# A change to a kernel

A Trainium2 kernel in raw Bass. Each change is traced through the code before it is run; then its result is given, and at the end why.

## The inputs

From the reference program:

~~~python
kernel_name = 'mk_prb_d1_jaxref_r4_38b7f1'
~~~

The reference program's inputs, by name, type and shape:

~~~text
L0_attn_x: float32 [2, 2048, 256]
L0_attn_time_decay: float32 [256]
L0_attn_time_first: float32 [256]
L0_attn_key_w: float32 [256, 256]
L0_attn_value_w: float32 [256, 256]
L0_attn_recep_w: float32 [256, 256]
L0_attn_out_w: float32 [256, 256]
L0_ffn_gate_w: float32 [8, 256]
L0_ffn_gate_b: float32 [8]
L0_ffn_w1: float32 [8, 256, 256]
L0_ffn_b1: float32 [8, 256]
L0_ffn_w3: float32 [8, 256, 256]
L0_ffn_b3: float32 [8, 256]
L0_ffn_w2: float32 [8, 256, 256]
L0_ffn_b2: float32 [8, 256]
L0_ffn_ws1: float32 [512, 256]
L0_ffn_bs1: float32 [512]
L0_ffn_ws3: float32 [512, 256]
L0_ffn_bs3: float32 [512]
L0_ffn_ws2: float32 [256, 512]
L0_ffn_bs2: float32 [256]
~~~

## The kernel

This version passes the check below. Parts that the changes do not touch are left out, as marked.

~~~python
from contextlib import ExitStack
import concourse.bass as bass
from concourse import mybir
F32 = mybir.dt.float32
F32R = mybir.dt.float32r
BF16 = mybir.dt.bfloat16
I32 = mybir.dt.int32
ALU = mybir.AluOpType
ACT = mybir.ActivationFunctionType
AX_X = mybir.AxisListType.X
ds = bass.ds
P = 128
B, T, C = 2, 2048, 256
TOK = B * T
E, TOPK = 8, 2
FF, SF = 256, 512
KC = C // P
KS = SF // P
TIMES = 256
STEP = B * TIMES
NSTEP = T // TIMES
Q = STEP // P
NT = TOK // P
HALF = TIMES // P
WALL = 2 * FF + C
# ... lines 26 to 29 left out
PIECE = 128
NPIECE = T // PIECE
PAIRS = TOPK * NT
BATCH = 8
class At:
    def __init__(self, u, r, n):
        self.u, self.r, self.n = u, r, n
    def plus(self, d):
        q, r = divmod(self.r + d, self.n)
        return At(self.u + q if q else self.u, r, self.n)
    @property
    def i(self):
        return self.u * self.n + self.r
    def uses(self, bufs):
        assert self.n % bufs == 0
        return self.u * (self.n // bufs) + self.r // bufs
    def buf(self, bufs):
        return self.r % bufs
def at_least(eng, sem, value):
    if isinstance(value, int) and value <= 0:
        return
    eng.wait_ge(sem, value)
class Own:
    def __init__(self, eng, sem):
        self.eng, self.sem, self.n = eng, sem, 0
    def mark(self, ins):
        ins.then_inc(self.sem, 1)
# ... lines 57 to 62 left out
class OwnIn:
    def __init__(self, eng, sem, at, per, done=0):
        self.eng, self.sem, self.base, self.per, self.n = eng, sem, at.i * per + done, per, 0
    def mark(self, ins):
        ins.then_inc(self.sem, 1)
# ... lines 68 to 73 left out
    def close(self):
        assert self.n == self.per, (self.n, self.per)
def build(nc, x, decay, first, wvr, wo, gate_w, gate_b, w_all, b_all, ws13, bs1, bs3, ws2, bs2, out):
    xn_d = nc.dram_tensor("xn_rows", (TOK, C), F32, kind="Internal").ap()
    xT_d = nc.dram_tensor("xn_columns", (P, NSTEP, KC * STEP), F32, kind="Internal").ap()
# ... lines 79 to 112 stand in the diff
                        [[(col0[:].rearrange("p k n -> p (k n)"), xT_d[:, 0, :]),
                          (vec_b1[:], bs1)],
                         [(raw_vr[:], wvr.rearrange("(k p) n -> p k n", p=P)),
                          (vec_b3[:], bs3)],
                         [(raw_s13[:], ws13.rearrange("(k p) n -> p k n", p=P))],
                         [(raw_o[:], wo.rearrange("(k p) n -> p k n", p=P)),
                          (raw_s2[:], ws2.rearrange("(k p) n -> p k n", p=P)),
                          (row_b2[:], bs2.rearrange("(a n) -> a n", a=1).broadcast_to([P, C]))]])
# ... lines 121 to 127 stand in the diff
        def bank(name, shape):
# ... lines 129 to 141 stand in the diff
        std = [sb(f"std{b}", [P, Q], F32) for b in range(2)]
        rstd = [sb(f"rstd{b}", [P, Q], F32) for b in range(2)]
        gw = sb("gw", [P, KC, E], F32)
        gb = sb("gb", [E, 1], F32)
        gated = [sb(f"gated{b}", [P, STEP], F32) for b in range(2)]
        BR = E * WALL // P
# ... lines 148 to 154 left out
        before = sb("before", [P, P], BF16)
        lane_i = sb("lane_i", [P, P], I32)
        lane = sb("lane", [P, P], F32)
# ... lines 158 to 173 stand in the diff
        start = sb("start", [P, E], F32)
        last_b = sb("last_b", [P, E], BF16)
        tile_no = sb("tile_no", [P, TILES, E], BF16)
        exp_f = sb("exp_f", [P, TILES], F32)
        slot_f = sb("slot_f", [P, PAIRS], F32)
        part_i = sb("part_i", [P, 2, PAIRS], I32)
# ... lines 180 to 189 left out
        ps_T = [[bank(f"ps_T{b}{k}", [P, STEP]) for k in range(KC)] for b in range(2)]
        ps_L = [bank(f"ps_L{b}", [P, Q, P]) for b in range(2)]
        ps_G = [bank(f"ps_G{b}", [E, STEP]) for b in range(2)]
        ps_cnt = ps_T[0][0][:].rearrange("p (h n) -> p h n", h=2)
        ps_tok = ps_T[1][0][:, 0:2 * TILES].rearrange("p (h t) -> p h t", h=2)
# ... lines 195 to 201 stand in the diff
        s_stat = sem("s_stat")
        s_var = sem("s_var")
        s_go = sem("s_go")
        s_std = sem("s_std")
        s_xn = sem("s_xn")
        s_T = sem("s_T")
        s_xT = sem("s_xT")
# ... lines 209 to 214 left out
        s_bzero = sem("s_bzero")
# ... lines 216 to 230 left out
        xv = x.rearrange("b (i h p) c -> i p b h c", h=HALF, p=P)
        xnv = xn_d.rearrange("(b i h p) c -> i p b h c", b=B, h=HALF, p=P)
        wv = w_all.rearrange("e (k p) n -> (e k) p n", p=P)
        EARLY = NSTEP - 3
        w_parts = [w[:].rearrange("p e k n -> p (e k) n") for w in (w_hi, w_lo)]
        with nc.Block() as block:
# ... lines 237 to 291 stand in the diff
                sp.wait_ge(s_bias, 32)
            @block.gpsimd
            def _(pool):
# ... lines 295 to 304 left out
                nc.gpsimd.iota(base_i[:].rearrange("p (i b h) -> p i b h", b=B, h=HALF),
                               pattern=[[TIMES, NSTEP], [T, B], [P, HALF]], base=0,
                               channel_multiplier=0).then_inc(s_const, 1)
                nc.gpsimd.iota(row_i[:], pattern=[[0, 1]], base=0, channel_multiplier=1).then_inc(s_const, 1)
# ... lines 309 to 315 stand in the diff
            @block.scalar
            def _(act):
                def root(a):
                    act.wait_ge(s_var, a.i + 1)
                    nc.scalar.activation(std[a.buf(2)][:], var[a.buf(2)][:], ACT.Sqrt).then_inc(s_std, 1)
                def logit(a):
                    act.wait_ge(s_L, a.i + 1)
                    at_least(act, s_LT, a.i - 1)
                    nc.scalar.activation(gated[a.buf(2)][0:E, :], ps_G[a.buf(2)][:], ACT.Identity, bias=gb[:]
                                         ).then_inc(s_Lg, 1)
                def step(a, more=True, first=False):
                    if more:
                        root(a.plus(1))
                    act.wait_ge(s_T, a.i + 1)
                    at_least(act, s_Tout[a.buf(2)], a.uses(2) * 16)
                    at_least(act, s_L, a.i - 1)
                    nc.scalar.activation(xT[a.buf(2)][:, 0, :], ps_T[a.buf(2)][0][:], ACT.Copy)
                    nc.scalar.activation(xT[a.buf(2)][:, 1, :], ps_T[a.buf(2)][1][:], ACT.Copy
# ... lines 334 to 372 stand in the diff
                    pe.wait_ge(s_xn, a.i + 1)
                    at_least(pe, s_xT, a.i - 1)
                    for k in range(KC):
                        for q in range(Q):
                            mm = nc.tensor.transpose(ps_T[a.buf(2)][k][:, q * P:(q + 1) * P],
                                                     xn[a.buf(2)][:, q, k * P:(k + 1) * P], ident[:])
                    mm.then_inc(s_T, 1)
                def gate(a):
                    pe.wait_ge(s_xT, a.i + 1)
                    at_least(pe, s_Lg, a.i - 1)
                    for k in range(KC):
                        mm = nc.tensor.matmul(ps_G[a.buf(2)][:], gw[:, k, :], xT[a.buf(2)][:, k, :],
                                              start=(k == 0), stop=(k == KC - 1))
                    mm.then_inc(s_L, 1)
                def back(a):
                    pe.wait_ge(s_Lg, a.i + 1)
                    at_least(pe, s_Lc, a.i - 1)
                    for q in range(Q):
                        mm = nc.tensor.transpose(ps_L[a.buf(2)][:, q, :], gated[a.buf(2)][:, q * P:(q + 1) * P],
                                                 ident[:])
# ... lines 393 to 417 stand in the diff
                nc.tensor.matmul(ps_cnt[:, 1, :], ones[:], mask[:].rearrange("p e j -> p (e j)"),
                                 start=True, stop=True).then_inc(s_cnt, 1)
                for n in range(PAIRS // BATCH):
# ... lines 421 to 430 left out
            def _(dve):
# ... lines 432 to 439 left out
                nc.vector.tensor_copy(ones2[:], pick2[:])
                nc.vector.memset(keep[:], 1.0)
                nc.vector.tensor_copy(before[:], before_f[:]).then_inc(s_mask, 1)
                dve.wait_ge(s_mask, 1)
                nc.vector.memset(keep[:, :, 0:1], 0.0)
# ... lines 445 to 453 stand in the diff
                        ins = nc.vector.bn_aggr(mv[a.buf(2)][:, q, :], stats[a.buf(2)][:, q, :])
                    own.link(ins)
                    own.close()
                    at_least(dve, s_std, a.i - 1)
                    nc.vector.tensor_scalar(var[a.buf(2)][:], mv[a.buf(2)][:, :, 1], EPS, None, ALU.add
                                            ).then_inc(s_var, 1)
                def norm(a):
                    own = OwnIn(dve, s_dve, a, 1)
                    dve.wait_ge(s_std, a.i + 1)
                    own.link(nc.vector.reciprocal(rstd[a.buf(2)][:], std[a.buf(2)][:]))
                    own.close()
# ... lines 465 to 471 stand in the diff
                def take(a):
                    dve.wait_ge(s_LT, a.i + 1)
                    nc.vector.tensor_copy(logits[:, ds(a.i * Q, Q), :], ps_L[a.buf(2)][:, :, 0:E]).then_inc(s_Lc, 1)
                dve.wait_ge(s_small, 80)
# ... lines 476 to 504 stand in the diff
                    t = slice(first_step * Q, last_step * Q)
                    count = (last_step - first_step) * Q
                    def wide(ap):
                        return ap[:, :, None].broadcast_to([P, count, E])
# ... lines 509 to 517 left out
                    for k in range(TOPK):
# ... lines 519 to 524 left out
                        if k == 0:
                            own.link(nc.vector.scalar_tensor_tensor(out=work[:, t], in0=hot[0][:, t], scalar=-2.0,
                                                                    in1=score[:, t], op0=ALU.mult, op1=ALU.add))
                            cur = work
                    nc.vector.tensor_tensor(mask[:].rearrange("p e j -> p j e")[:, t], hot[0][:, t], hot[1][:, t],
                                            ALU.add).then_inc(s_mask, 1)
# ... lines 531 to 537 stand in the diff
                    hi, lo = (w[:, i, :] for w in w_parts)
                    nc.vector.tensor_tensor(lo, w_raw[i % NW], hi.bitcast(F32), ALU.subtract).then_inc(s_wlo, 1)
                split(0)
                split(1)
# ... lines 542 to 555 left out
                nc.vector.tensor_copy(last_b[:], last[:])
                own.link(nc.vector.tensor_tensor(start[:], last[:], ntile[:], ALU.subtract))
# ... lines 558 to 563 stand in the diff
                    own.link(nc.vector.tensor_reduce(slot_f[:, k * NT:(k + 1) * NT], work2[:], AX_X, ALU.add))
                own.link(nc.vector.tensor_scalar(slot_f[:], slot_f[:], 0.0, float(TILES * P - 1), ALU.max, ALU.min))
                own.link(nc.vector.tensor_copy(slots[:].rearrange("p k j -> p (k j)"), slot_f[:]))
                own.mark(nc.vector.tensor_scalar(part_i[:, 0, :], slots[:].rearrange("p k j -> p (k j)"), 7, None,
                                                 ALU.arith_shift_right))
# ... lines 569 to 575 stand in the diff
                        dve.wait_ge(s_hotk, n - 1)
                        dve.wait_ge(s_hotd, n - 1)
                    nc.vector.tensor_tensor(hot_tile[n % 2][:],
                                            part_b[:, 0, sl][:, None, :].broadcast_to([P, TILES, BATCH]),
# ... lines 580 to 596 left out
                    nc.vector.tensor_tensor(hot_tok[n % 2][:, 1], hot_tile[n % 2][:],
                                            base_b[:, tj:tj + BATCH][:, None, :].broadcast_to([P, TILES, BATCH]),
                                            ALU.mult).then_inc(s_hotd, 1)
                    for i in SPLIT_AFTER[n]:
                        split(i)
                dve.wait_ge(s_hotmm, PAIRS // BATCH)
                own.link(nc.vector.tensor_copy(tok_f[:], ps_tok[:, 0, :]))
                own.link(nc.vector.tensor_tensor(tok_f[:], ps_tok[:, 1, :], tok_f[:], ALU.add))
                nc.vector.tensor_scalar(tile_tok[:], tok_f[:], 0.0, float(TOK - 1), ALU.max, ALU.min
                                        ).then_inc(s_tok, 1)
def run_experts(nc, xn_d, y_d, y_stored, tab_d, vec_tf, vec_td, ident, tile_tok, tile_exp, w_hi, w_lo, bias_hl, ones2,
                cuts, loads):
    with ExitStack() as ctx:
        def sb(name, shape, dt):
            return ctx.enter_context(nc.sbuf_tensor(name, shape, dt))
        def bank(name, shape):
            return ctx.enter_context(nc.psum_tensor(name, shape, F32))
        def sem(name):
            return ctx.enter_context(nc.semaphore(name))
        NG = 4
        picked = [sb(f"picked{b}", [P, 1], I32) for b in range(NG)]
        xg = [sb(f"xg{b}", [P, C], F32) for b in range(NG)]
        x_hi = [sb(f"x_hi{b}", [P, KC, P], F32R) for b in range(2)]
        x_lo = [sb(f"x_lo{b}", [P, KC, P], F32R) for b in range(2)]
        act1 = [sb(f"act1{b}", [P, FF], F32) for b in range(2)]
        hid = [sb(f"hid{b}", [P, FF], F32) for b in range(2)]
        h_hi = [sb(f"h_hi{b}", [P, KC, P], F32R) for b in range(2)]
        h_lo = [sb(f"h_lo{b}", [P, KC, P], F32R) for b in range(2)]
        y = [sb(f"y{b}", [P, C], F32) for b in range(2)]
        s_p = sb("s_p", [P, KC, PIECE + 1], F32)
        s_b = sb("s_b", [P, KC, PIECE + 1], F32)
        grow = sb("grow", [P, KC], F32)
        zero = sb("zero", [P, 1], F32)
# ... lines 630 to 655 left out
        c_yc = sem("c_yc")
# ... lines 657 to 674 left out
        with nc.Block() as block:
            @block.sync
            def _(sp):
                def store(a):
                    sp.wait_ge(c_yc, a.i + 1)
                    sp.dma_start(y_d[ds(a.i * P, P), :], y[a.buf(2)][:]).then_inc(y_stored[a.buf(2)], 16)
# ... lines 681 to 702 left out
            def _(pool):
                def gather(a):
                    at_least(pool, c_tx, a.i - NG + 1)
                    nc.gpsimd.tensor_copy(picked[a.buf(NG)][:], tile_tok[:, ds(a.i, 1)]).then_inc(c_idx, 1)
# ... lines 707 to 727 left out
                def turn(v, first=False, count=4):
                    gather(At(v, 0, 4))
                    if not first:
                        factors(v - 2)
                    for r in range(1, count):
                        gather(At(v, r, 4))
                    denominator(v - 1)
# ... lines 735 to 742 left out
                for n, (raw, hi, lo) in enumerate(cuts):
                    pool.wait_ge(c_whi, n + 1)
                    nc.gpsimd.tensor_tensor(lo[:], raw[:], hi[:].bitcast(F32), ALU.subtract).then_inc(c_wlo, 1)
            @block.tensor
            def _(pe):
                def turn_x(a):
                    pe.wait_ge(c_gath[a.buf(NG)], (a.uses(NG) + 1) * 16)
# ... lines 750 to 754 left out
                def experts(u, first, last):
# ... lines 756 to 779 left out
                def down(a, e):
                    pe.wait_ge(c_hlo, a.i + 1)
                    at_least(pe, c_yc, a.i - 1)
                    three(ps_y[a.buf(2)][:], h_hi[a.buf(2)], h_lo[a.buf(2)], e, slice(2 * FF, WALL)).then_inc(c_y, 1)
                LAST = (TILES - 1) // 8
                COUNT = TILES - 8 * LAST
                NUMBERS = {0: (-1, 2), 1: (3, 3), 2: (4, 5), 4: (6, 7), 6: (8, 9)}
                def turn(u, first=False, last=False):
                    es = {}
                    count = COUNT if last else 8
                    for r in range(count):
                        a = At(u, r, 8)
                        if r in NUMBERS:
                            lo, hi = NUMBERS[r]
                            lo, hi = max(lo, 0) if first else lo, min(hi, count - 1) if last else hi
                            if lo <= hi:
                                es.update(experts(u, lo, hi))
                        turn_h(a)
                        if not last or r + 3 < count:
                            turn_x(a.plus(3))
                        if not first or r > 0:
                            down(a.plus(-1), es[r - 1])
                        if not last or r + 2 < count:
                            up(a.plus(2), es[r + 2])
                    if last:
                        down(At(u, count - 1, 8), es[count - 1])
# ... lines 806 to 816 left out
            def _(act):
                def cut_x(a):
                    act.wait_ge(c_tx, a.i + 1)
                    at_least(act, c_g, a.i - 1)
                    nc.scalar.activation(x_hi[a.buf(2)][:], ps_x[a.buf(2)][:], ACT.Copy).then_inc(c_xhi, 1)
# ... lines 822 to 826 left out
                def cut_h(a):
                    act.wait_ge(c_th, a.i + 1)
                    at_least(act, c_y, a.i - 1)
                    nc.scalar.activation(h_hi[a.buf(2)][:], ps_h[a.buf(2)][:], ACT.Copy, scale=0.5).then_inc(c_hhi, 1)
                def result(a):
                    act.wait_ge(c_y, a.i + 1)
                    at_least(act, y_stored[a.buf(2)], a.uses(2) * 16)
                    nc.scalar.activation(y[a.buf(2)][:], ps_y[a.buf(2)][:], ACT.Copy).then_inc(c_yc, 1)
# ... lines 835 to 846 left out
                def halves(u):
# ... lines 848 to 853 left out
                    nc.scalar.activation(sides[:, 2], dif[:, 0], ACT.Relu, scale=-1.0).then_inc(t_sides, 1)
                def exps_decay(u):
# ... lines 856 to 859 left out
                    nc.scalar.activation(decay[:], sides[:, 1], ACT.Exp, scale=-1.0).then_inc(t_exp, 1)
                def exps_first(u):
# ... lines 862 to 866 left out
                    nc.scalar.activation(firsts[:, 1], sides[:, 2], ACT.Exp, scale=-1.0).then_inc(t_exp_f, 1)
                def turn(u):
                    for r in range(4):
                        tile(At(u, r, 4))
                        if r == 0:
                            exps_decay(u)
                        if r == 1:
                            exps_first(u)
                        if r == 3:
                            halves(u)
# ... lines 877 to 882 left out
                act.wait_ge(c_ld, sum(map(len, loads)) * 16)
                for r in range(REST):
                    for raw, hi, _ in cuts[r:r + 1]:
                        nc.scalar.activation(hi[:], raw[:], ACT.Copy).then_inc(c_whi, 1)
# ... lines 887 to 889 left out
            def _(dve):
# ... lines 891 to 895 left out
                def gate(a):
                    dve.wait_ge(c_silu, a.i + 1)
                    nc.vector.scalar_tensor_tensor(out=act1[a.buf(2)][:], in0=act1[a.buf(2)][:], scalar=1.0,
                                                   in1=ps_g[a.buf(2)][:, 0:FF], op0=ALU.add, op1=ALU.mult
                                                   ).then_inc(c_gate, 1)
# ... lines 901 to 919 left out
                def differences(u):
# ... lines 921 to 925 left out
                    for c in range(KC):
                        ins = nc.vector.tensor_tensor_scan(out=s_p[:, c, 1:PIECE + 1],
# ... lines 928 to 935 left out
                def difference(i):
                    n, c = divmod(i, KC)
                    vec = (vec_tf, vec_td)[n]
                    ins = nc.vector.scalar_tensor_tensor(out=dif[:, n, c, :], in0=s_p[:, c, 0:PIECE],
                                                         scalar=vec[:, c:c + 1], in1=s_p[:, c, 0:PIECE],
                                                         op0=ALU.add, op1=ALU.subtract)
                    if i == 2 * KC - 1:
                        ins.then_inc(t_dif, 1)
                def scan_b(u):
# ... lines 945 to 949 left out
                    for c in range(KC):
                        ins = nc.vector.tensor_tensor_scan(out=s_b[:, c, 1:PIECE + 1], data0=decay[:, c, :],
                                                           data1=one[:].broadcast_to([P, PIECE]), initial=s_b[:, c, 0:1],
                                                           op0=ALU.mult, op1=ALU.add)
                    ins.then_inc(t_bb, 1)
                def invert(u, c):
                    dve.wait_ge(t_den, u)
                    ins = nc.vector.reciprocal(rden[:, c, :], den[:, c, :])
                    if c == KC - 1:
                        ins.then_inc(t_rec, 1)
                def turn(u):
                    for r in range(4):
                        tile(At(u, r, 4))
                        if r == 0:
                            differences(u)
                        if r == 1:
                            scan_b(u)
                            difference(2)
                        if r == 2:
                            difference(3)
                            invert(u, 0)
                        if r == 3:
                            invert(u, 1)
# ... lines 973 to 976 left out
                nc.vector.tensor_scalar(grow[:], vec_td[:], 0.0, None, ALU.max).then_inc(t_own, 1)
                dve.wait_ge(t_own, 1)
                nc.vector.tensor_scalar(feed[:], vec_td[:], -10000.0, None, ALU.add).then_inc(t_feed, 1)
# ... lines 980 to 999 left out
def mix(nc, x, xT_d, y_d, y_stored, tab_d, out, slots, gates, vr_hi, vr_lo, raw_s13, raw_o, raw_s2,
        col0, col_hi0, col_lo0, vec_b1, vec_b3, row_b2):
    with ExitStack() as ctx:
        def sb(name, shape, dt):
            return ctx.enter_context(nc.sbuf_tensor(name, shape, dt))
        def bank(name, shape):
            return ctx.enter_context(nc.psum_tensor(name, shape, F32))
        def sem(name):
            return ctx.enter_context(nc.semaphore(name))
        s13_hi, s13_lo = (sb(f"s13_{s}", [P, KC, 2 * SF], F32R) for s in ("hi", "lo"))
        o_hi, o_lo = (sb(f"o_{s}", [P, KC, C], F32R) for s in ("hi", "lo"))
        s2_hi, s2_lo = (sb(f"s2_{s}", [P, KS, C], F32R) for s in ("hi", "lo"))
        splits = ((raw_s13, s13_hi, s13_lo), (raw_o, o_hi, o_lo), (raw_s2, s2_hi, s2_lo))
        xT = [col0, sb("col1", [P, KC, STEP], F32)]
# ... lines 1014 to 1040 left out
        b_whi = sem("b_whi")
# ... lines 1042 to 1073 left out
        with nc.Block() as block:
            @block.sync
            def _(sp):
                def load_cols(a):
                    at_least(sp, b_xhi, a.i - 2)
                    at_least(sp, b_xlo, a.i - 2)
                    sp.dma_start(xT[a.buf(2)][:].rearrange("p k n -> p (k n)"),
                                 xT_d[:, ds(a.i, 1), :].rearrange("p o n -> p (o n)")).then_inc(b_xT[a.buf(2)], 16)
# ... lines 1082 to 1099 left out
                def step(a, first, left):
                    if left > 1:
                        load_cols(a.plus(2))
                        load_table(a.plus(2))
                    for b in range(B):
                        sp.wait_ge(b_fin, a.i * Q + (b + 1) * HALF)
                        sp.dma_start(ov[ds(a.i, 1), :, b, :, :].rearrange("o p h c -> p (o h) c"),
                                     res[a.buf(2)][:, b * HALF:(b + 1) * HALF, :]).then_inc(b_ost[a.buf(2)], 16)
                    if left > 1:
                        load_rows(a.plus(2))
                steps(sp, step)
                for b in range(2):
                    sp.wait_ge(b_ost[b], NSTEP // 2 * 32)
            @block.gpsimd
            def _(pool):
                def gather(a):
                    at_least(pool, b_slot, a.i * TOPK - TOPK)
                    nc.gpsimd.tensor_copy(picked[a.buf(2)][:], slots[:, :, ds(a.i * Q, Q)]).then_inc(b_idx, 1)
# ... lines 1118 to 1130 left out
                def bias(a):
                    pool.wait_ge(b_res[a.buf(2)], (a.uses(2) + 1) * 32)
                    nc.gpsimd.tensor_tensor(res[a.buf(2)][:], res[a.buf(2)][:],
                                            row_b2[:, None, :].broadcast_to([P, Q, C]), ALU.add).then_inc(b_xb, 1)
                def step(a, first, left):
                    bias(a)
                    if left > 0:
                        cut(a.plus(1))
                        gather(a.plus(1))
                for b in range(2):
                    pool.wait_ge(y_stored[b], (TILES + 1 - b) // 2 * 16)
# ... lines 1142 to 1144 left out
            def _(pe):
# ... lines 1146 to 1164 left out
                def shared(a):
                    for m in range(KS):
                        if m < 2:
                            at_least(pe, b_fin, a.i * Q - Q + 2 * m + 2)
                        else:
                            pe.wait_ge(b_h, a.i * KS + m - 1)
# ... lines 1171 to 1173 left out
                def outputs(a, last=False):
# ... lines 1175 to 1183 left out
                    if last:
                        pe.wait_ge(b_h, a.i * KS + KS - 1)
                        for q in range(early):
                            mixed(q)
                        for m in range(KS - 1):
                            pe.wait_ge(b_slo, a.i * KS + m + 1)
                            for q in range(early):
                                hidden(q, m)
                    pe.wait_ge(b_slo, a.i * KS + KS)
# ... lines 1193 to 1204 left out
                def step(a, first, left):
                    values(a)
                    if first:
                        pe.wait_ge(b_wlo, 1)
                    else:
                        outputs(a.plus(-1))
                    shared(a)
                    if first:
                        pe.wait_ge(b_wlo, 3)
# ... lines 1214 to 1216 left out
            def _(act):
                def cut_x(a):
                    act.wait_ge(b_xT[a.buf(2)], (a.uses(2) + a.buf(2)) * 16)
                    at_least(act, b_z, a.i * KS - KS)
                    nc.scalar.activation(x_hi[a.buf(2)][:], xT[a.buf(2)][:], ACT.Copy).then_inc(b_xhi, 1)
# ... lines 1222 to 1231 left out
                def silu(a, m):
                    act.wait_ge(b_z, a.i * KS + m + 1)
# ... lines 1234 to 1236 left out
                def cut_s(a, m):
                    act.wait_ge(b_h, a.i * KS + m + 1)
                    at_least(act, b_o, a.i * Q)
                    nc.scalar.activation(s_hi[:, m, :], hid[m % 2][:], ACT.Copy).then_inc(b_shi, 1)
                def step(a, first, left):
                    receive(a)
                    if left > 0:
                        cut_x(a.plus(1))
                    second = isinstance(a.i, int) and a.i == 1
                    if second:
                        silu(a, 0)
                    if not first:
                        cut_a(a)
                    if not second:
                        silu(a, 0)
                    silu(a, 1)
                    if first:
                        cut_a(a)
                    for m in range(KS):
                        cut_s(a, m)
                        if m + 2 < KS:
                            silu(a, m + 2)
                for raw, hi, _ in splits:
                    nc.scalar.activation(hi[:], raw[:], ACT.Copy).then_inc(b_whi, 1)
                steps(act, step)
            @block.vector
            def _(dve):
                def wide(ap):
                    return ap[:, :, None, :].broadcast_to([P, KC, B, TIMES])
                def time_mix(a, first, second):
# ... lines 1267 to 1270 left out
                    dve.wait_ge(b_tab[a.buf(2)], (a.uses(2) + 1) * 32)
                    own.mark(nc.vector.tensor_tensor(part_v[:], v, wide(tab[:, 2]), ALU.mult))
                    for c in range(KC):
                        for b in range(B):
                            ins = nc.vector.tensor_tensor_scan(
# ... lines 1276 to 1297 left out
                def experts(a, g):
                    buf, k = a.buf(2), g // 2
                    if g == 0:
                        dve.wait_ge(b_xb, a.i + 1)
                        dve.wait_ge(b_gath[buf], (a.uses(2) + 1) * 16 * TOPK * Q)
                    if g == 2:
                        dve.wait_ge(b_slot, a.i * TOPK + 1)
                    for q in (g % 2 * 2, g % 2 * 2 + 1):
                        ins = nc.vector.scalar_tensor_tensor(
# ... lines 1307 to 1309 left out
                    if g % 2:
                        ins.then_inc(b_slot, 1)
                def add_outputs(a, q0=0, q1=Q):
                    dve.wait_ge(b_slot, a.i * TOPK + TOPK)
                    for q in range(q0, q1):
                        dve.wait_ge(b_o, a.i * Q + q + 1)
# ... lines 1316 to 1321 left out
                def hidden(a, m):
                    dve.wait_ge(b_silu, a.i * KS + m + 1)
# ... lines 1324 to 1328 left out
                def cut_s(a, m):
                    dve.wait_ge(b_shi, a.i * KS + m + 1)
                    nc.vector.tensor_tensor(s_lo[:, m, :], hid[m % 2][:], s_hi[:, m, :].bitcast(F32), ALU.subtract
                                            ).then_inc(b_slo, 1)
                def step(a, first, left):
# ... lines 1334 to 1363 left out
                for n, (raw, hi, lo) in enumerate(splits):
                    dve.wait_ge(b_whi, n + 1)
                    nc.vector.tensor_tensor(lo[:], raw[:], hi[:].bitcast(F32), ALU.subtract).then_inc(b_wlo, 1)
# ... lines 1367 to 1404 left out
~~~

## The check

Each version is built for the chip and then run in the instruction-level simulator with its race detector on. The run must end, and the outputs must be finite and agree with the reference within bounds. A version can fail by a data race, a semaphore race, a deadlock, NaN or inf, wrong values, a read of memory that it has not written, or a refusal by the build. The simulator fills memory that was never written with NaN and refuses most reads of bytes that still belong to an earlier tile.

## Change 1, to the kernel above

~~~diff
--- before.py
+++ after.py
@@ -79,34 +79,34 @@
     tab_d = nc.dram_tensor("mix_tables", (T // PIECE, P, 3, KC, PIECE), F32, kind="Internal").ap()
     y_d = nc.dram_tensor("expert_rows", (TILES * P, C), F32, kind="Internal").ap()
     with ExitStack() as kept:
-        def sb(name, shape, dt, stack=kept):
-            return stack.enter_context(nc.sbuf_tensor(name, shape, dt))
+        def sb(name, shape, dt, stack=kept, side=None):
+            return stack.enter_context(nc.sbuf_tensor(name, shape, dt, side=side))
         ident = sb("ident", [P, P], F32)
         slots = sb("slots", [P, TOPK, NT], I32)
         gates = sb("gates", [P, TOPK, NT], F32)
         tile_tok = sb("tile_tok", [P, TILES], I32)
         tile_exp = sb("tile_exp", [P, TILES], I32)
-        raw_s13 = sb("raw_s13", [P, KC, 2 * SF], F32)
-        raw_s2 = sb("raw_s2", [P, KS, C], F32)
-        raw_o = sb("raw_o", [P, KC, C], F32)
-        vr_hi, vr_lo = (sb(f"vr_{s}", [P, KC, 2 * C], F32R) for s in ("hi", "lo"))
-        col0 = sb("col0", [P, KC, STEP], F32)
-        col_hi0 = sb("col_hi0", [P, KC, STEP], F32R)
-        col_lo0 = sb("col_lo0", [P, KC, STEP], F32R)
         vec_tf = sb("vec_tf", [P, KC], F32)
         vec_td = sb("vec_td", [P, KC], F32)
-        vec_b1 = sb("vec_b1", [P, KS], F32)
-        vec_b3 = sb("vec_b3", [P, KS], F32)
-        row_b2 = sb("row_b2", [P, C], F32)
         y_stored = [kept.enter_context(nc.semaphore(f"y_stored{b}")) for b in range(2)]
         with ExitStack() as experts:
-            w_hi = sb("w_hi", [P, E, KC, WALL], F32R, experts)
-            w_lo = sb("w_lo", [P, E, KC, WALL], F32R, experts)
-            bias_hl = sb("bias_hl", [P, E, WALL], F32R, experts)
-            ones2 = sb("ones2", [P, P], F32R, experts)
-            raw_vr = sb("raw_vr", [P, KC, 2 * C], F32, experts)
+            w_hi = sb("w_hi", [P, E, KC, WALL], F32R, experts, "right")
+            w_lo = sb("w_lo", [P, E, KC, WALL], F32R, experts, "right")
+            bias_hl = sb("bias_hl", [P, E, WALL], F32R, experts, "right")
+            ones2 = sb("ones2", [P, P], F32R, experts, "right")
             route(nc, x, first, decay, vec_tf, vec_td, gate_w, gate_b, w_all, b_all, xn_d, xT_d, ident, slots, gates,
-                  tile_tok, tile_exp, w_hi, w_lo, bias_hl, ones2, raw_s13, raw_s2, raw_vr, col0)
+                  tile_tok, tile_exp, w_hi, w_lo, bias_hl, ones2)
+            raw_s13 = sb("raw_s13", [P, KC, 2 * SF], F32)
+            raw_s2 = sb("raw_s2", [P, KS, C], F32)
+            raw_o = sb("raw_o", [P, KC, C], F32)
+            vr_hi, vr_lo = (sb(f"vr_{s}", [P, KC, 2 * C], F32R) for s in ("hi", "lo"))
+            col0 = sb("col0", [P, KC, STEP], F32)
+            col_hi0 = sb("col_hi0", [P, KC, STEP], F32R)
+            col_lo0 = sb("col_lo0", [P, KC, STEP], F32R)
+            vec_b1 = sb("vec_b1", [P, KS], F32)
+            vec_b3 = sb("vec_b3", [P, KS], F32)
+            row_b2 = sb("row_b2", [P, C], F32)
+            raw_vr = sb("raw_vr", [P, KC, 2 * C], F32, experts, "right")
             run_experts(nc, xn_d, y_d, y_stored, tab_d, vec_tf, vec_td, ident, tile_tok, tile_exp, w_hi, w_lo, bias_hl,
                         ones2,
                         [(raw_vr, vr_hi, vr_lo), (col0, col_hi0, col_lo0)],
@@ -121,7 +121,7 @@
         mix(nc, x, xT_d, y_d, y_stored, tab_d, out, slots, gates, vr_hi, vr_lo, raw_s13, raw_o, raw_s2,
             col0, col_hi0, col_lo0, vec_b1, vec_b3, row_b2)
 def route(nc, x, first, decay, vec_tf, vec_td, gate_w, gate_b, w_all, b_all, xn_d, xT_d, ident, slots, gates,
-          tile_tok, tile_exp, w_hi, w_lo, bias_hl, ones2, spare_x, spare_n0, spare_n1, spare_t):
+          tile_tok, tile_exp, w_hi, w_lo, bias_hl, ones2):
     with ExitStack() as ctx:
         def sb(name, shape, dt):
             return ctx.enter_context(nc.sbuf_tensor(name, shape, dt))
@@ -129,13 +129,13 @@
             return ctx.enter_context(nc.psum_tensor(name, shape, F32))
         def sem(name):
             return ctx.enter_context(nc.semaphore(name))
-        xin = [spare_x[:, b, :].rearrange("p (q c) -> p q c", q=Q) for b in range(2)]
-        xn = [spare_n0, spare_n1[:].rearrange("p k n -> p (k n)").rearrange("p (q c) -> p q c", q=Q)]
-        xT = [spare_t, sb("xT1", [P, KC, STEP], F32)]
-        NW = 4
-        w_raw = [t[:].rearrange("p k n -> p (k n)")[:, 0:WALL] for t in (spare_n0, spare_n1, *xT)]
-        later = spare_x[:].rearrange("p k n -> p (k n)")
-        maps = [later[:, n * NT * E:(n + 1) * NT * E] for n in range(7)]
+        NX = 4
+        xin = [sb(f"xin{b}", [P, Q, C], F32) for b in range(NX)]
+        xn = [sb(f"xn{b}", [P, Q, C], F32) for b in range(2)]
+        xT = [sb(f"xT{b}", [P, KC, STEP], F32) for b in range(2)]
+        NW = NX + 4
+        w_raw = [t[:].rearrange("p k n -> p (k n)")[:, 0:WALL] for t in (*xin, *xn, *xT)]
+        maps = [sb(f"map{n}", [P, NT * E], F32) for n in range(7)]
         stats = [sb(f"stats{b}", [P, Q, 6], F32) for b in range(2)]
         mv = [sb(f"mv{b}", [P, Q, 2], F32) for b in range(2)]
         var = [sb(f"var{b}", [P, Q], F32) for b in range(2)]
@@ -158,16 +158,16 @@
         desc_i = sb("desc_i", [P, E], I32)
         desc = sb("desc", [P, E], F32)
         logits = sb("logits", [P, NT, E], F32)
-        score = maps[0].rearrange("p (j e) -> p j e", e=E)
-        work = maps[1].rearrange("p (j e) -> p j e", e=E)
-        work2 = maps[2].rearrange("p (j e) -> p j e", e=E)
-        hot = [maps[3 + k].rearrange("p (j e) -> p j e", e=E) for k in range(TOPK)]
+        score = maps[0][:].rearrange("p (j e) -> p j e", e=E)
+        work = maps[1][:].rearrange("p (j e) -> p j e", e=E)
+        work2 = maps[2][:].rearrange("p (j e) -> p j e", e=E)
+        hot = [maps[3 + k][:].rearrange("p (j e) -> p j e", e=E) for k in range(TOPK)]
         red = sb("red", [P, NT], F32)
         red2 = sb("red2", [P, NT], F32)
         mask = sb("mask", [P, E, NT], BF16)
         keep = sb("keep", [P, E, NT], F32)
-        filled = maps[5].rearrange("p (e j) -> p e j", e=E)
-        place = maps[6].rearrange("p (e j) -> p e j", e=E)
+        filled = maps[5][:].rearrange("p (e j) -> p e j", e=E)
+        place = maps[6][:].rearrange("p (e j) -> p e j", e=E)
         ntile_i = sb("ntile_i", [P, E], I32)
         ntile = sb("ntile", [P, E], F32)
         last = sb("last", [P, E], F32)
@@ -195,7 +195,7 @@
         s_const = sem("s_const")
         s_pool = sem("s_pool")
         s_small = sem("s_small")
-        s_xin = [sem(f"s_xin{b}") for b in range(2)]
+        s_xin = [sem(f"s_xin{b}") for b in range(NX)]
         s_w = [sem(f"s_w{b}") for b in range(NW)]
         s_whi = sem("s_whi")
         s_wlo = sem("s_wlo")
@@ -237,55 +237,51 @@
             @block.sync
             def _(sp):
                 def load_x(a):
-                    at_least(sp, s_xn, a.i - 1)
+                    at_least(sp, s_xn, a.i - NX + 1)
                     for b in range(B):
-                        sp.dma_start(xin[a.buf(2)][:, b * HALF:(b + 1) * HALF, :],
+                        sp.dma_start(xin[a.buf(NX)][:, b * HALF:(b + 1) * HALF, :],
                                      xv[ds(a.i, 1), :, b, :, :].rearrange("o p h c -> p (o h) c")
-                                     ).then_inc(s_xin[a.buf(2)], 16)
-                def load_w(a):
-                    at_least(sp, s_wlo, a.i - NW + 1)
-                    sp.dma_start(w_raw[a.buf(NW)], wv[ds(a.i, 1)].rearrange("o p n -> p (o n)")
-                                 ).then_inc(s_w[a.buf(NW)], 16)
-                load_x(At(0, 0, 2))
+                                     ).then_inc(s_xin[a.buf(NX)], 16)
+                def load_w(i):
+                    at_least(sp, s_wlo, i - NW + 1)
+                    sp.dma_start(w_raw[i % NW], wv[ds(i, 1)].rearrange("o p n -> p (o n)")).then_inc(s_w[i % NW], 16)
+                load_x(At(0, 0, NSTEP))
                 sp.dma_start(gw[:], gate_w).then_inc(s_small, 16)
                 sp.dma_start(gb[:], gate_b.rearrange("(n a) -> n a", a=1)).then_inc(s_small, 16)
                 sp.dma_start(vec_tf[:], first).then_inc(s_small, 16)
                 sp.dma_start(vec_td[:], decay).then_inc(s_small, 16)
                 sp.dma_start(b_raw[:], b_all.rearrange("(p r) -> p r", p=P)).then_inc(s_small, 16)
-                load_x(At(0, 1, 2))
-                def step(a, more=True):
-                    at_least(sp, s_xn, a.i + 1)
-                    if more:
-                        load_x(a.plus(2))
+                for i in range(1, NX):
+                    load_x(At(0, i, NSTEP))
+                def step(a):
+                    sp.wait_ge(s_xn, a.i + 1)
+                    if a.i + NX < NSTEP:
+                        load_x(a.plus(NX))
                     for b in range(B):
                         sp.dma_start(xnv[ds(a.i, 1), :, b, :, :].rearrange("o p h c -> p (o h) c"),
                                      xn[a.buf(2)][:, b * HALF:(b + 1) * HALF, :]
                                      ).then_inc(s_xout[a.buf(2)], 16)
-                    at_least(sp, s_xT, a.i + 1)
+                    sp.wait_ge(s_xT, a.i + 1)
                     sp.dma_start(xT_d[:, ds(a.i, 1), :].rearrange("p o n -> p (o n)"),
                                  xT[a.buf(2)][:].rearrange("p k n -> p (k n)")
                                  ).then_inc(s_Tout[a.buf(2)], 16)
-                step(At(0, 0, 2))
-                step(At(0, 1, 2))
-                with sp.Fori(1, NSTEP // 2 - 1) as u:
-                    step(At(u, 0, 2))
-                    step(At(u, 1, 2))
-                step(At(NSTEP // 2 - 1, 0, 2), False)
-                step(At(NSTEP // 2 - 1, 1, 2), False)
+                    if a.i + NX >= NSTEP:
+                        load_w(a.i + NX - NSTEP)
+                for i in range(NSTEP):
+                    step(At(0, i, NSTEP))
                 sp.wait_ge(s_T, NSTEP)
                 for b in range(2):
                     sp.wait_ge(s_xout[b], NSTEP // 2 * 32)
-                    load_w(At(0, b, NW))
+                    load_w(NX + b)
                 sp.wait_ge(s_L, NSTEP)
                 for b in range(2):
                     sp.wait_ge(s_Tout[b], NSTEP // 2 * 16)
-                    load_w(At(0, 2 + b, NW))
-                with sp.Fori(1, E * KC // NW) as u:
-                    for r in range(NW):
-                        load_w(At(u, r, NW))
+                    load_w(NX + 2 + b)
+                for i in range(NW, E * KC):
+                    load_w(i)
                 sp.wait_ge(s_bhi, 1)
                 sp.wait_ge(s_blo, 1)
-                sp.wait_ge(s_bzero, 1)
+                sp.wait_ge(s_bzero, NSTEP)
                 bias = bias_hl[:].rearrange("h e n -> h (e n)").bitcast(F32)
                 sp.dma_start(bias[0:1, :].rearrange("o (p r) -> o p r", p=P), b_hi[:].bitcast(F32)).then_inc(s_bias, 16)
                 sp.dma_start(bias[1:2, :].rearrange("o (p r) -> o p r", p=P), b_lo[:].bitcast(F32)).then_inc(s_bias, 16)
@@ -309,7 +305,6 @@
                 nc.gpsimd.iota(desc_i[:], pattern=[[-1, E]], base=E, channel_multiplier=0).then_inc(s_const, 1)
                 for b in range(2):
                     nc.gpsimd.memset(gated[b][:], 0.0).then_inc(s_const, 1)
-                nc.gpsimd.memset(bias_hl[:].rearrange("h e n -> h (e n)").bitcast(F32), 0.0).then_inc(s_bzero, 1)
                 nc.gpsimd.memset(pick2[:], 0.0).then_inc(s_two, 1)
                 pool.wait_ge(s_two, 1)
                 nc.gpsimd.memset(pick2[0:2, :], 1.0).then_inc(s_two, 1)
@@ -334,39 +329,39 @@
                                          ).then_inc(s_xT, 1)
                     if not first:
                         logit(a.plus(-1))
-                def split(a):
-                    act.wait_ge(s_w[a.buf(NW)], (a.uses(NW) + 1) * 16)
-                    nc.scalar.activation(w_parts[0][:, ds(a.i, 1), :].rearrange("p o n -> p (o n)"),
-                                         w_raw[a.buf(NW)], ACT.Copy).then_inc(s_whi, 1)
+                    nc.scalar.activation(bias_hl[:, a.i, :].bitcast(F32), ident[:, 0:1].broadcast_to([P, WALL]),
+                                         ACT.Copy, scale=0.0).then_inc(s_bzero, 1)
+                def split(i):
+                    act.wait_ge(s_w[i % NW], (i // NW + 1) * 16)
+                    nc.scalar.activation(w_parts[0][:, i, :], w_raw[i % NW], ACT.Copy).then_inc(s_whi, 1)
                 act.wait_ge(s_small, 80)
                 act.wait_ge(s_const, 8)
-                root(At(0, 0, 2))
-                step(At(0, 0, 2), first=True)
-                step(At(0, 1, 2))
-                with act.Fori(1, NSTEP // 2 - 1) as u:
-                    step(At(u, 0, 2))
-                    step(At(u, 1, 2))
+                assert E == NSTEP
+                root(At(0, 0, NSTEP))
+                step(At(0, 0, NSTEP), first=True)
+                for i in range(1, NSTEP - 2):
+                    step(At(0, i, NSTEP))
                 def exps(n, first_step, last_step):
                     t = slice(first_step * Q, last_step * Q)
                     act.wait_ge(s_shift, n + 1)
                     nc.scalar.activation(score[:, t], work[:, t], ACT.Exp).then_inc(s_exp, 1)
-                step(At(NSTEP // 2 - 1, 0, 2))
+                step(At(0, NSTEP - 2, NSTEP))
                 exps(0, 0, EARLY)
-                step(At(NSTEP // 2 - 1, 1, 2), False)
-                logit(At(NSTEP // 2 - 1, 1, 2))
+                step(At(0, NSTEP - 1, NSTEP), False)
+                logit(At(0, NSTEP - 1, NSTEP))
+                split(0)
+                split(1)
                 exps(1, EARLY, NSTEP)
-                half = E * KC // 2
-                for n in range(half):
-                    split(At(0, n, half))
+                for i in range(2, NW):
+                    split(i)
                 for n in range(PAIRS // BATCH):
-                    if n < half:
-                        split(At(1, n, half))
                     act.wait_ge(s_hott, n + 1)
                     if n >= 2:
                         act.wait_ge(s_hotmm, n - 1)
                     nc.scalar.activation(hot_tok[n % 2][:, 0], hot_tile[n % 2][:], ACT.Copy, scale=row[:]
                                          ).then_inc(s_hotk, 1)
-                assert half == PAIRS // BATCH
+                    split(NW + n)
+                assert NW + PAIRS // BATCH == E * KC
             @block.tensor
             def _(pe):
                 def turn(a):
@@ -393,25 +388,13 @@
                     mm.then_inc(s_LT, 1)
                 pe.wait_ge(s_const, 6)
                 pe.wait_ge(s_small, 80)
-                turn(At(0, 0, 2))
-                turn(At(0, 1, 2))
-                gate(At(0, 0, 2))
-                turn(At(1, 0, 2))
-                gate(At(0, 1, 2))
-                back(At(0, 0, 2))
-                turn(At(1, 1, 2))
-                gate(At(1, 0, 2))
-                back(At(0, 1, 2))
-                with pe.Fori(2, NSTEP // 2) as u:
-                    turn(At(u, 0, 2))
-                    gate(At(u - 1, 1, 2))
-                    back(At(u - 1, 0, 2))
-                    turn(At(u, 1, 2))
-                    gate(At(u, 0, 2))
-                    back(At(u - 1, 1, 2))
-                gate(At(NSTEP // 2 - 1, 1, 2))
-                back(At(NSTEP // 2 - 1, 0, 2))
-                back(At(NSTEP // 2 - 1, 1, 2))
+                for i in range(NSTEP + 2):
+                    if i < NSTEP:
+                        turn(At(0, i, NSTEP))
+                    if 0 < i <= NSTEP:
+                        gate(At(0, i - 1, NSTEP))
+                    if i > 1:
+                        back(At(0, i - 2, NSTEP))
                 pe.wait_ge(s_mask, 3)
                 nc.tensor.matmul(ps_cnt[:, 0, :], before[:], mask[:].rearrange("p e j -> p (e j)"),
                                  start=True, stop=True)
@@ -445,9 +428,9 @@
                 PER = 2
                 def measure(a):
                     own = OwnIn(dve, s_stat, a, PER)
-                    dve.wait_ge(s_xin[a.buf(2)], (a.uses(2) + 1) * 32)
+                    dve.wait_ge(s_xin[a.buf(NX)], (a.uses(NX) + 1) * 32)
                     for q in range(Q):
-                        ins = nc.vector.bn_stats(stats[a.buf(2)][:, q, :], xin[a.buf(2)][:, q, :])
+                        ins = nc.vector.bn_stats(stats[a.buf(2)][:, q, :], xin[a.buf(NX)][:, q, :])
                     own.link(ins)
                     dve.sem_inc(s_go, 1)
                     for q in range(Q):
@@ -465,7 +448,7 @@
                     at_least(dve, s_T, a.i - 1)
                     at_least(dve, s_xout[a.buf(2)], a.uses(2) * 32)
                     for q in range(Q):
-                        ins = nc.vector.tensor_scalar(xn[a.buf(2)][:, q, :], xin[a.buf(2)][:, q, :],
+                        ins = nc.vector.tensor_scalar(xn[a.buf(2)][:, q, :], xin[a.buf(NX)][:, q, :],
                                                       mv[a.buf(2)][:, q, 0:1], rstd[a.buf(2)][:, q:q + 1],
                                                       ALU.subtract, ALU.mult)
                     ins.then_inc(s_xn, 1)
@@ -476,29 +459,13 @@
                 nc.vector.tensor_copy(b_hi[:], b_raw[:]).then_inc(s_bhi, 1)
                 dve.wait_ge(s_bhi, 1)
                 nc.vector.tensor_tensor(b_lo[:], b_raw[:], b_hi[:].bitcast(F32), ALU.subtract).then_inc(s_blo, 1)
-                measure(At(0, 0, 2))
-                norm(At(0, 0, 2))
-                measure(At(0, 1, 2))
-                norm(At(0, 1, 2))
-                measure(At(1, 0, 2))
-                norm(At(1, 0, 2))
-                measure(At(1, 1, 2))
-                norm(At(1, 1, 2))
-                take(At(0, 0, 2))
-                measure(At(2, 0, 2))
-                with dve.Fori(2, NSTEP // 2 - 1) as u:
-                    norm(At(u, 0, 2))
-                    take(At(u - 2, 1, 2))
-                    measure(At(u, 1, 2))
-                    norm(At(u, 1, 2))
-                    take(At(u - 1, 0, 2))
-                    measure(At(u + 1, 0, 2))
-                L = NSTEP // 2 - 1
-                norm(At(L, 0, 2))
-                take(At(L - 2, 1, 2))
-                measure(At(L, 1, 2))
-                norm(At(L, 1, 2))
-                take(At(L - 1, 0, 2))
+                measure(At(0, 0, NSTEP))
+                for i in range(NSTEP):
+                    if i + 1 < NSTEP:
+                        measure(At(0, i + 1, NSTEP))
+                    norm(At(0, i, NSTEP))
+                    if i > 1:
+                        take(At(0, i - 2, NSTEP))
                 own = Own(dve, s_dve)
                 own.n = NSTEP
                 def choose(n, first_step, last_step):
@@ -531,7 +498,8 @@
                 dve.wait_ge(s_xn, NSTEP)
                 choose(0, 0, EARLY)
                 for n in range(EARLY, NSTEP):
-                    take(At(n // 2, n % 2, 2))
+                    if n >= NSTEP - 2:
+                        take(At(0, n, NSTEP))
                 choose(1, EARLY, NSTEP)
                 def split(i):
                     dve.wait_ge(s_whi, i + 1)
@@ -558,6 +526,7 @@
                 own.link(nc.vector.scalar_tensor_tensor(out=place[:], in0=start[:, :, None].broadcast_to([P, E, NT]),
                                                         scalar=float(P), in1=place[:], op0=ALU.mult, op1=ALU.add))
                 split(2)
+                split(3)
                 for k in range(TOPK):
                     own.link(nc.vector.tensor_tensor(work2[:], hot[k][:], place[:].rearrange("p e j -> p j e"),
                                                      ALU.mult))
@@ -569,7 +538,7 @@
                 own.link(nc.vector.tensor_scalar(part_i[:, 1, :], slots[:].rearrange("p k j -> p (k j)"), P - 1, None,
                                                  ALU.bitwise_and))
                 own.link(nc.vector.tensor_copy(part_b[:], part_i[:]))
-                SPLIT_AFTER = [(3, 4), (5, 6), (7,), (8,), (9, 10), (11, 12), (13,), (14, 15)]
+                SPLIT_AFTER = [(4, 5), (6, 7), (8, 9), (10,), (11,), (12, 13), (14,), (15,)]
                 for n in range(PAIRS // BATCH):
                     sl = slice(n * BATCH, (n + 1) * BATCH)
                     if n >= 2:
~~~

### Trace

1. Diff in order.
- Top level: `sb` gains `side`. `w_hi`, `w_lo`, `bias_hl`, `ones2`, `raw_vr` go "right". `raw_*`, `vr_*`, `col*`, `vec_b*`, `row_b2` are allocated after `route`.
- `route` buffers: four `xin`, own `xn` and `xT`, NW = 8, seven `map` tensors; `s_xin` becomes 4 and `s_w` 8.
- SP: Fori unrolled, x loads 4 deep, w loads started inside `step`.
- Pool: the `bias_hl` memset goes.
- ACT: `bias_hl` is zeroed one slice per step (`s_bzero`); splits reordered.
- PE: unrolled turn/gate/back.
- DVE: `measure(i+1)` ahead of `norm(i)`, takes moved, `split(3)` added, `SPLIT_AFTER` changed.

2. Constants. STEP = 512, NSTEP = 8, Q = 4, NT = 32, WALL = 768, E*KC = 16, PAIRS = 64, 8 batches. `assert E == NSTEP` is 8 == 8. `NW + PAIRS // BATCH` is 16. `uses` asserts 8 % 4 and 8 % 2, both zero.

3. Does it fit? During `route` the right side holds 49152 + 49152 + 24576 + 512 = 123392 bytes per partition. The kept left side is under 2 KiB. Big route buffers: `xin` 16384, `xn` 8192, `xT` 8192, maps 7168, `gated` 4096, together 44032. That gives about 169 KiB of text-visible tensors counting 2 KiB kept; the remaining small ones (`logits` 1024, `keep` 1024, lanes, hot buffers and others) are some 23 KiB. The Trainium skill's SBUF page gives about 208 KiB usable. In `run_experts` the same tensors live as before. The total is well clear of the limit.

4. Do frees nest? Left: the early kept tensors, route's own (popped on return), then `raw_s13` onwards, then the run_experts ones (popped), then mix. Right: `w_hi` up to `raw_vr`, popped with `experts`. Each side is a stack. Bytes reused after `route` need its DMAs finished: SP waits `s_xout`, `s_Tout`, `s_bias` 32, and every `s_w` load is waited by an ACT split. `col0` is filled from `xT_d[:, 0, :]` by the unchanged load list, so its new place loses no data.

5. x loads. `load_x(i)` waits `s_xn >= i-3`. i = 0..3: none. i = 4, issued in step 0: `s_xn >= 1`, norm(0) has read `xin[0]`, and measure(0) came earlier on DVE. i = 7: `s_xn >= 4`, norm(3). Measures wait `(i//4 + 1) * 32`: 32 for 0..3, 64 for 4..7; each second load is issued only after the first was waited for. No count can be met by mixed increments.

6. w loads over those buffers. Step 4 issues `load_w(0)` into `xin[0]` after `s_xn >= 5`, so norm(4), its last reader, is done. Step 7 puts w3 in `xin[3]` after `s_xn >= 8`. w4, w5 take `xn` after `s_T >= 8` and `s_xout[b] >= 128` (4 uses of 32). w6, w7 take `xT` after `s_L >= 8` and `s_Tout[b] >= 64`. w8 waits `s_wlo >= 1`; w15 waits `s_wlo >= 8`. DVE's subtract follows `s_whi`, so both readers are covered.

7. `bias_hl`. Who zeroes all of it? ACT step i writes `bias_hl[:, a.i, :]`, i = 0..7 = E slices, each incrementing `s_bzero`; SP waits `s_bzero, NSTEP` = 8 before the two row DMAs. Source `ident[:, 0:1]` with `scale=0.0`: is `ident` written? Its writer is not printed, but ACT is past `s_T >= i+1`, after PE's transpose read `ident`, so any write PE relied on is ordered before. 1*0 and 0*0 are finite. The fp32 SBUF broadcast source is legal for ACT, and Copy with a scale is already used.

8. DVE buffers of two in the new order norm(i-1), take(i-3), measure(i+1), norm(i). Does measure(i+1) overwrite `mv[(i+1)%2]` while norm(i-1) reads it? `bn_aggr` follows `own.link(ins)` on `bn_stats` (its body is left out; the name and count PER = 2 indicate a wait on that instruction), and the queue is FIFO, so that wait covers norm(i-1), issued before `bn_stats`, too. `var`: `at_least(dve, s_std, a.i - 1)` for measure(i+1) is i, so root(i-1) has read it. `std`: root(i+1) waits `s_var >= i+2`, which follows norm(i-1)'s reciprocal. Closed by the program order of DVE plus that wait.

9. Cycle among DVE, ACT, PE, trip i = 4. measure(5) needs x5 (SP step 1) and `s_std >= 4` (root(3), ACT step 2). norm(4) needs `s_std >= 5`: root(4) opens ACT step 3 and needs `s_var >= 5`, already done. It also needs `s_T >= 3` and `s_xout[0] >= 64` (stores 0 and 2). take(2) needs `s_LT >= 3`: PE trip 4 does turn(4) (`s_xn >= 5`, done; `s_xT >= 3`), gate(3) (`s_xT >= 4`, ACT step 3), back(2) (`s_Lg >= 3`, logit(2) at the end of step 3, needing `s_L >= 3` from trip 3). All behind already issued work. Trip 0 has only zero or negative thresholds beyond its own inputs.

10. Tail. ACT step(6) does root(7), logit(5), then `exps(0)`. DVE's norm(7) needs `s_std >= 8`, done; take(5) needs back(5) in PE trip 7, whose gate(6) needs `s_xT >= 7`, done in step 6. Then `choose(0, 0, 5)` feeds `s_shift`, ACT proceeds to step 7; logit(6), logit(7) release back(6), back(7) (`s_Lc >= 6` met by takes 0..5). Takes in the loop are 0..5 and the conditional adds 6, 7: all eight, once. In `choose`, logits up to step 4: take(4) precedes norm(7), covered by `dve.wait_ge(s_xn, NSTEP)`. The wait for take(7) before `choose(1)` is in left-out unchanged lines; the take/choose adjacency there is unaltered.

11. Split order. DVE: 0, 1, 2, 3, then 4..15, twelve entries over eight batches. ACT does 0..7 before the loop, 8+n in batch n after `s_hotk`. After batch 2 DVE needs `s_whi >= 10`: ACT batch 1, with `s_hott >= 2` and w9 (`s_wlo >= 2`). After batch 5 it needs 14: ACT batch 5, `s_hott >= 6` (given earlier in the same batch), `s_hotmm >= 4`, w13 (`s_wlo >= 6`; 12 done). After batch 7: `s_hott >= 8`, `s_hotmm >= 6`, w15 with `s_wlo >= 8`. ACT's split(0) and split(1) before `exps(1)` need only w0 and w1, issued in SP steps 4 and 5. No cycle.

12. Other edges. `ps_cnt` aliases `ps_T[0][0]`: PE waits `s_mask >= 3`, after `choose(1)`, which needs ACT's `exps(1)`, after ACT's reads. Maps now have private bytes, so the lost ordering with `xin` does not matter. Six more semaphores are a small rise.

13. Weighing. The riskiest new access is `load_w(i + NX - NSTEP)` landing in `xin` while normalisation runs; `sp.wait_ge(s_xn, a.i + 1)` closes it. The `bias_hl` zeroing is closed by the count of 8. What remains is the unshown `side` argument and hidden lines. The forecast is a pass.

Verdict before the run: it passes the check (chance of passing: 88 in 100).

### Result

The version failed with a data race.

~~~text
RaceCondition: Single-core race (core 0)
WRITE(o_hi) without proper synchronization with prior op READ(y0) that updates y_stored0 to 576, but this WRITE only waited on y_stored0 >= 560. The prior op is SDMA packets on HWDGE queue of SP (qSPDynamicHW) engines 0,1,2,3,4,5,6,7,8,9,10,11,12,13,14,15 (#173 on engine 0).
Prior Instruction I-1079 :  SP DMACopy wait:S[c_yc]>=71 out=[dt.float32@expert_rows_set+2293760:[[256, 128], [1, 256]]] in=[dt.float32@y0_set:[[256, 128], [1, 256]]] queue=qSPDynamicHW mode=Copy oob_is_err=True cce_op=AluOpType.bypass single_packet=False ant_dge_precooked=True  update:S[y_stored0]+=16
Current Instruction I-5276 : ACT Activation out=[dt.float32r@o_hi_set:[[512, 128], [1, 512]]] in=[dt.float32@raw_o_set:[[512, 128], [1, 512]], 0, 1, 0] func=ActivationFunctionType.Copy  update:S[b_whi]++1
~~~

## Trying a fix

The message sets the ACT write of `o_hi`, in `mix`, against the SP store of `y0` from `run_experts`. The store waits `c_yc >= 71`, so it is tile 70, the 36th of buffer 0, and raises `y_stored0` to 576. ACT waited only in `result`: `a.uses(2) * 16` is 35 * 16 = 560, the stores before that one. `s13_hi` and `s13_lo` fill 16384 bytes, as do `xg` to `h_lo`; hence `y0` and `y1` lie under `o_hi` and, past it, the start of `o_lo`. Putting `w_hi`, `w_lo`, `bias_hl` and `ones2` on the right made the overlap: before, they kept `y0` and `y1` clear of `mix`'s tensors. Only Pool waits for the final counts. ACT needs both before its split loop; DVE's `o_lo` follows through `b_whi`. Waiting there keeps the new layout.

~~~diff
--- before.py
+++ after.py
@@ -1226,4 +1226,6 @@
                         if m + 2 < KS:
                             silu(a, m + 2)
+                for b in range(2):
+                    act.wait_ge(y_stored[b], (TILES + 1 - b) // 2 * 16)
                 for raw, hi, _ in splits:
                     nc.scalar.activation(hi[:], raw[:], ACT.Copy).then_inc(b_whi, 1)
~~~

ACT now waits for every store of both `y` buffers, 576 on `y_stored0`, before it writes `o_hi`, and `b_whi` carries that order to DVE's `o_lo`. The counts are those Pool already waits for, and the stores depend on nothing in `mix`, so no cycle arises and no space is added. The main risk is another reuse of `run_experts` bytes hidden behind this one, such as a table buffer under a load in unshown lines. A pass is likely. Chance of passing: 86 in 100.

The patched version passed the check.

The run confirms that two waits on ACT suffice for the check; the patched version was not run on a chip. The patch cures the fault and keeps all of the change. It orders slightly more than needed: the `raw_s13` split, whose outputs end below `y0`, also waits, so its overlap with the last stores is given up. By the printed sizes, waiting only before the `raw_o` split would do; that was not run. The `y1` wait was not tested alone.

## Why change 1 failed

A compute engine that overwrites a DMA's source bytes must be ordered after that DMA's completion, which the full count of its completion semaphore shows; popping a tensor from the stack orders nothing. Before the change no such wait was needed for the `y` buffers, because 123392 + 4096 = 127488 bytes of `experts` tensors lay below the `run_experts` buffers, which put `y0` and `y1` above all that `mix` allocates. A chip is exposed too: the Trainium skill's DMA page says only the full semaphore count shows a transfer done, so a late read could store `o_hi` data.

The trace in hindsight. Step 4 went wrong. It says "Bytes reused after `route` need its DMAs finished", checks route's DMAs, and lists "the run_experts ones (popped), then mix" without asking the same of that second handover.

The printed code showed the fault: the DMA in `store` has its final count awaited, in printed lines, only by Pool in `mix`, and summing the printed shapes from the common base shows the overlap.

Step 3's "In `run_experts` the same tensors live as before" is true of sizes and misses that their addresses moved relative to `mix`. Its "about 169 KiB" is also a slip: 123392 + 44032 + 2048 = 169472 bytes, about 165.5 KiB. Step 13 named the wrong access as the riskiest.

To carry over. When a change moves allocations between sides or scopes, recompute which later tensors land on each freed buffer, and for every DMA that may still read or write it check that a compute engine writing the new tensor is ordered after the full final count, not the count of the previous use.
